# A change to a kernel

A Trainium2 kernel in raw Bass. Each change is traced through the code before it is run; then its result is given, and at the end why.

## The inputs

From the reference program:

~~~python
kernel_name = 'mk_dlrm_tower_d1_rec_r8_ea4f64'
~~~

The reference program's inputs, by name, type and shape:

~~~text
dense_ctx: float32 [1024, 16]
ids: int32 [1024, 32]
tbl_0: float32 [1000, 16]
tbl_1: float32 [12500, 16]
tbl_2: float32 [125000, 16]
tbl_3: float32 [12500, 16]
tbl_4: float32 [125000, 16]
tbl_5: float32 [1250, 16]
tbl_6: float32 [1000, 16]
tbl_7: float32 [1000, 16]
tbl_8: float32 [1250, 16]
tbl_9: float32 [125000, 16]
tbl_10: float32 [1000, 16]
tbl_11: float32 [12500, 16]
tbl_12: float32 [125000, 16]
tbl_13: float32 [125000, 16]
tbl_14: float32 [1000, 16]
tbl_15: float32 [1250, 16]
tbl_16: float32 [125000, 16]
tbl_17: float32 [12500, 16]
tbl_18: float32 [125000, 16]
tbl_19: float32 [12500, 16]
tbl_20: float32 [1000, 16]
tbl_21: float32 [12500, 16]
tbl_22: float32 [125000, 16]
tbl_23: float32 [125000, 16]
tbl_24: float32 [125000, 16]
tbl_25: float32 [1000, 16]
tbl_26: float32 [125000, 16]
tbl_27: float32 [1000, 16]
tbl_28: float32 [1250, 16]
tbl_29: float32 [1000, 16]
tbl_30: float32 [125000, 16]
tbl_31: float32 [12500, 16]
W_top1: float32 [208, 512]
b_top1: float32 [512]
W_top2: float32 [512, 256]
b_top2: float32 [256]
W_top3: float32 [256, 1]
L0_rec_W0: float32 [32, 32, 64]
L0_rec_W1: float32 [32, 64, 64]
L0_rec_W2: float32 [32, 64, 64]
~~~

## The kernel

This version passes the check below.

~~~python
from contextlib import ExitStack
import concourse.bass as bass
from concourse import mybir
F32 = mybir.dt.float32
I32 = mybir.dt.int32
U32 = mybir.dt.uint32
ALU = mybir.AluOpType
RELU = mybir.ActivationFunctionType.Relu
AX_X = mybir.AxisListType.X
B, M, D = 1024, 32, 16
K = 64
Q = 4
CHUNK = 512
PAIR = 2 * CHUNK
NP = B * D // PAIR
BC = CHUNK // D
GPP = 2 * BC // Q
HG = GPP // 2
T = M // Q
DVE_UNITS = 6
POOL_UNITS = 2
RING = 4
M_BUFS = 3
L0_UNITS = 2
PER_ITER = 2 * DVE_UNITS + L0_UNITS
F1, F2 = 512, 256
NCTX = 16
def build(nc, ids, limits, tables, wa, wb, w1, w2, wt1, bt1, wt2, bt2, wt3, dense, out):
    ctx = ExitStack()
    with ctx:
        def sb(name, shape, dt=F32):
            return ctx.enter_context(nc.sbuf_tensor(name, shape, dt))
        def pb(name, shape):
            return ctx.enter_context(nc.psum_tensor(name, shape, F32))
        def sem(name):
            return ctx.enter_context(nc.semaphore(name))
        x0_dram = nc.dram_tensor("x0_scratch", [NP, 2 * M, PAIR], F32).ap()
        ids_sb = sb("ids_sb", [128, NP * GPP], I32)
        lim_sb = sb("lim_sb", [128, 2])
        rows_sb = sb("rows_sb", [128, NP * GPP], U32)
        row_now = [sb(f"row_now{i}", [128, GPP], U32) for i in range(2)]
        gath = [sb(f"gath{i}", [128, GPP, D]) for i in range(2)]
        x_rep = sb("x_rep", [128, PAIR])
        x_rot = sb("x_rot", [128, 5, PAIR])
        m_rep = sb("m_rep", [128, M_BUFS * T, PAIR])
        wa_sb = sb("wa_sb", [128, 5, K])
        wb_sb = sb("wb_sb", [128, 4, K])
        w0_sb = sb("w0_sb", [128, 4, K])
        w_sb = [None, sb("w1_sb", [128, 2, T, K]), sb("w2_sb", [128, 2, T, K])]
        b1_sb = sb("b1_sb", [128, F1 // 128])
        b2_sb = sb("b2_sb", [128, F2 // 128])
        state = [sb(f"state{l}", [128, CHUNK]) for l in range(3)]
        z_sb = [sb(f"z{l}_sb", [128, NP, BC]) for l in range(3)]
        xb_pool = [sb(f"xb_pool{l}", [128, PAIR]) for l in range(2)]
        prod = sb("prod", [128, RING, 2, PAIR])
        prod16 = sb("prod16", [M, PAIR])
        prod_pool = sb("prod_pool", [128, POOL_UNITS, 2, PAIR])
        z01 = x_rot[:, 0, :]
        z2c = x_rot[0:K + NCTX, 1, :]
        wt2_sb = x_rot[:, 2, :].rearrange("p (c f) -> p c f", f=F2)
        wt1a = x_rot[:, 3, 0:F1]
        wt1b = x_rot[0:K + NCTX, 3, F1:2 * F1]
        wt3_sb = x_rot[:, 4, 0:F2 // 128]
        h1 = prod[:, 0:2, :, :].rearrange("p a b c -> p (a b) c")
        h2 = prod[:, 2, :, :]
        y_sb = prod[0:1, 3, 0, :]
        rep = [pb(f"rep{v}", [128, PAIR]) for v in range(2)]
        acc = [[pb("acc0", [128, CHUNK])] * 2, [pb(f"acc1_{i}", [128, CHUNK]) for i in range(2)],
               [pb("acc2", [128, CHUNK])] * 2]
        top = [rep[0][:, 0:CHUNK], rep[0][:, CHUNK:PAIR], rep[1][:, 0:CHUNK], rep[1][:, CHUNK:PAIR]]
        ids_in = sem("ids_in")
        w0_in = sem("w0_in")
        w1_in = sem("w1_in")
        w2_in = sem("w2_in")
        top_in = sem("top_in")
        rows_ready = sem("rows_ready")
        w0_summed = sem("w0_summed")
        w0_ready = sem("w0_ready")
        rows_staged = sem("rows_staged")
        gathered = [sem(f"gathered{i}") for i in range(2)]
        x0_stored = sem("x0_stored")
        x_in = sem("x_in")
        m_in = [sem(f"m_in{i}") for i in range(2)]
        unit_ready = sem("unit_ready")
        unit_used = sem("unit_used")
        p16_ready = sem("p16_ready")
        p16_used = sem("p16_used")
        pool_ready = sem("pool_ready")
        pool_used = sem("pool_used")
        rep_ready = sem("rep_ready")
        state_ready = [sem(f"state_ready{l}") for l in range(3)]
        z_ready = [sem(f"z_ready{l}") for l in range(3)]
        xb_ready = [sem(f"xb_ready{l}") for l in range(2)]
        sp_passed = sem("sp_passed")
        pool_passed = sem("pool_passed")
        z_in = [sem(f"z_in{i}") for i in range(2)]
        top_ready = sem("top_ready")
        top_read = sem("top_read")
        h2_ready = sem("h2_ready")
        y_done = sem("y_done")
        y_ready = sem("y_ready")
        out_done = sem("out_done")
        def after(eng, s, count):
            if isinstance(count, int) and count <= 0:
                return
            eng.wait_ge(s, count)
        def apart(eng, mark, s, count):
            eng.wait_ge(s, count)
            if not isinstance(count, int):
                eng.sem_inc(mark, 1)
        def units_before(p):
            if isinstance(p, int) and p == 0:
                return L0_UNITS
            return PER_ITER * p + L0_UNITS - DVE_UNITS - (L0_UNITS if isinstance(p, int) and p == NP else 0)
        def layer2_at(p):
            if isinstance(p, int) and p == NP:
                return 0
            return L0_AT if isinstance(p, int) and p == NP - 1 else L2_AT
        def slot_of(p, par, n):
            if isinstance(p, int):
                return (units_before(p) + n) % RING
            return (PER_ITER * par + L0_UNITS - DVE_UNITS + n) % RING
        def pool_before(p):
            return 0 if isinstance(p, int) and p == 0 else 2 * POOL_UNITS * p - POOL_UNITS
        L0_AT, L2_AT = DVE_UNITS, DVE_UNITS + L0_UNITS
        ORDER0 = T // 2
        assert 2 * PER_ITER % RING == 0
        def reps_before(p):
            if isinstance(p, int) and p == 0:
                return 2
            return 4 * p - (2 if isinstance(p, int) and p == NP else 0)
        def m_tiles(p, t, n):
            first = p % M_BUFS * T + t
            return m_rep[:, first:first + n, :] if isinstance(p, int) else m_rep[:, bass.ds(first, n), :]
        def pairs(eng, body, first, last):
            for p in range(first):
                body(p, p % 2, p // 2)
            with eng.Fori(first // 2, last // 2) as s:
                for par in range(2):
                    body(2 * s + par, par, s)
            for p in range(last, NP + 1):
                body(p, p % 2, p // 2)
        block = ctx.enter_context(nc.Block())
        @block.sync
        def _(sp):
            sp.dma_start(ids_sb[:, :], ids).then_inc(ids_in, 16)
            sp.dma_start(lim_sb[:, :], limits).then_inc(ids_in, 16)
            sp.dma_start(wa_sb[:, :, :], wa).then_inc(w0_in, 16)
            sp.dma_start(wb_sb[:, :, :], wb).then_inc(w0_in, 16)
            sp.dma_start(w_sb[1][:, :, :, :], w1).then_inc(w1_in, 16)
            sp.dma_start(w_sb[2][:, :, :, :], w2).then_inc(w2_in, 16)
            def store_x0(p, par, s):
                apart(sp, sp_passed, gathered[par], 16 * GPP * (s + 1))
                for q in range(Q):
                    dst = x0_dram[p, :, PAIR // Q * q:PAIR // Q * (q + 1)].rearrange("(again m) c -> m again c", again=2)
                    src = gath[par][M * q:M * q + M, :, :].rearrange("m g d -> m (g d)")
                    sp.dma_start(dst, src[:, None, :].to_broadcast([M, 2, PAIR // Q])).then_inc(x0_stored, 16)
                apart(sp, sp_passed, x0_stored, 64 * (p + 1))
            def load_x(p):
                for q in range(Q):
                    sp.dma_start(x_rep[M * q:M * q + M, :], x0_dram[p, 0:M, :]).then_inc(x_in, 16)
                    tiles = 5 if q == 0 else 4
                    rows = x0_dram[p, q:q + 1, :]
                    src = bass.AP(rows.tensor, rows.offset, [[PAIR, M], [Q * PAIR, tiles], [1, PAIR]])
                    sp.dma_start(x_rot[M * q:M * q + M, 0:tiles, :], src).then_inc(x_in, 16)
            def load_m(p, par):
                for q in range(Q):
                    first = p % M_BUFS * T
                    dst = m_rep[M * q:M * q + M, first:first + T, :] if isinstance(p, int) else \
                        m_rep[M * q:M * q + M, bass.ds(first, T), :]
                    rows = x0_dram[p, q:q + 1, :]
                    src = bass.AP(rows.tensor, rows.offset, [[0, M], [Q * PAIR, T], [1, PAIR]])
                    sp.dma_start(dst, src).then_inc(m_in[par], 16)
            store_x0(0, 0, 0)
            load_x(0)
            load_m(0, 0)
            store_x0(1, 1, 0)
            sp.wait_ge(unit_ready, L0_UNITS)
            sp.wait_ge(p16_ready, 1)
            load_x(1)
            def body(p, par, s):
                peeled = isinstance(p, int)
                if not peeled or p + 1 < NP:
                    if not peeled or p > 1:
                        apart(sp, sp_passed, unit_ready, units_before(p))
                        apart(sp, sp_passed, pool_ready, pool_before(p))
                    load_m(p + 1, 1 - par)
                if not peeled or p + 2 < NP:
                    store_x0(p + 2, par, s + 1)
                    apart(sp, sp_passed, unit_ready, units_before(p) + L2_AT)
                    apart(sp, sp_passed, p16_ready, p + 2)
                    load_x(p + 2)
            pairs(sp, body, 2, NP - 2)
            sp.wait_ge(unit_ready, units_before(NP - 2) + L2_AT)
            sp.wait_ge(p16_ready, NP)
            for src, dst in ((wt1[0:2 * K, :], wt1a), (wt1[2 * K:3 * K + NCTX, :], wt1b), (wt2, wt2_sb), (wt3, wt3_sb),
                             (bt1, b1_sb[:, :]), (bt2, b2_sb[:, :]), (dense, z2c[K:K + NCTX, :])):
                sp.dma_start(dst, src).then_inc(top_in, 16)
            for half in range(2):
                ps = slice(NP // 2 * half, NP // 2 * half + NP // 2)
                for l, dst in ((0, z01[0:K, :]), (1, z01[K:2 * K, :]), (2, z2c[0:K, :])):
                    sp.wait_ge(z_ready[l], ps.stop)
                    v = dst.rearrange("k (p a b) -> k p a b", a=2, b=BC)
                    for a in range(2):
                        sp.dma_start(v[:, ps, a, :], z_sb[l][K * a:K * a + K, ps, :]).then_inc(z_in[half], 16)
            sp.wait_ge(y_ready, 2)
            sp.dma_start(out.rearrange("b one -> one b"), y_sb).then_inc(out_done, 16)
            sp.wait_ge(out_done, 16)
        @block.gpsimd
        def _(pool):
            pool.wait_ge(rows_ready, 1)
            def stage(p, par):
                if isinstance(p, int):
                    src = rows_sb[:, GPP * p:GPP * p + GPP]
                else:
                    src = rows_sb[:, bass.ds(p * GPP, GPP)]
                nc.gpsimd.tensor_copy(row_now[par][:, :], src).then_inc(rows_staged, 1)
                apart(pool, pool_passed, rows_staged, p + 1)
            def gather(par, first, count):
                for g in range(first, first + count):
                    pool.indirect_dma_start(
                        out=gath[par][:, g, :], out_offset=None, in_=tables,
                        in_offset=bass.IndirectOffsetOnAxis(ap=row_now[par][:, g:g + 1], axis=0),
                    ).then_inc(gathered[par], 16)
            for p in range(2):
                stage(p, p)
                gather(p, 0, GPP)
            def products(l, p, number):
                apart(pool, pool_passed, xb_ready[l - 1], p + 1)
                for u in range(POOL_UNITS):
                    if not isinstance(number, int) or number + u - POOL_UNITS + 1 > 0:
                        apart(pool, pool_passed, pool_used, number + u - POOL_UNITS + 1)
                    nc.gpsimd.tensor_tensor(
                        prod_pool[:, u, :, :], m_tiles(p, T - 2 * POOL_UNITS + 2 * u, 2),
                        xb_pool[l - 1][:, None, :].to_broadcast([128, 2, PAIR]), ALU.mult,
                    ).then_inc(pool_ready, 1)
            def body(p, par, s):
                peeled = isinstance(p, int)
                if not peeled or p < NP:
                    apart(pool, pool_passed, m_in[par], 64 * (s + 1))
                    products(1, p, pool_before(p))
                if peeled and p == 0:
                    pool.wait_ge(x0_stored, 64)
                    stage(2, 0)
                    gather(0, 0, HG)
                if not peeled or p + 2 < NP:
                    gather(par, HG, HG)
                if not peeled or p > 0:
                    products(2, p - 1, pool_before(p) + (POOL_UNITS if not peeled or p < NP else 0))
                if not peeled or p + 3 < NP:
                    pool.wait_ge(x0_stored, 64 * (p + 2))
                    stage(p + 3, 1 - par)
                    gather(1 - par, 0, HG)
            pairs(pool, body, 2, NP - 4)
        @block.vector
        def _(dve):
            dve.wait_ge(ids_in, 32)
            nc.vector.tensor_scalar(rows_sb[:, :], ids_sb[:, :], lim_sb[:, 0:1], lim_sb[:, 1:2],
                                    ALU.min, ALU.add).then_inc(rows_ready, 1)
            dve.wait_ge(w0_in, 32)
            nc.vector.tensor_tensor(w0_sb[:, :, :], wa_sb[:, 0:4, :], wb_sb[:, :, :], ALU.add).then_inc(w0_summed, 1)
            dve.wait_ge(w0_summed, 1)
            nc.vector.tensor_copy(w0_sb[0:M, 0, :], wa_sb[0:M, 0, :]).then_inc(w0_ready, 1)
            def unit(number, slot, in0, in1):
                after(dve, unit_used, number - RING + 1)
                nc.vector.tensor_tensor(prod[:, slot, :, :], in0, in1[:, None, :].to_broadcast([128, 2, PAIR]),
                                        ALU.mult).then_inc(unit_ready, 1)
            def layer0(p, number, slot):
                dve.wait_ge(x_in, 128 * (p + 1))
                for u in range(L0_UNITS):
                    unit(number + u, (slot + u) % RING, x_rot[:, 2 * u:2 * u + 2, :], x_rep)
                after(dve, p16_used, p)
                nc.vector.tensor_tensor(prod16[:, :], x_rot[0:M, 4, :], x_rep[0:M, :], ALU.mult).then_inc(p16_ready, 1)
            def sum_d(l, p):
                dve.wait_ge(state_ready[l], p + 1)
                if isinstance(p, int):
                    dst = z_sb[l][:, p, :]
                else:
                    dst = z_sb[l][:, bass.ds(p, 1), :].rearrange("k o b -> k (o b)")
                nc.vector.tensor_reduce(out=dst, in_=state[l][:, :].rearrange("k (b d) -> k b d", d=D),
                                        op=ALU.add, axis=AX_X).then_inc(z_ready[l], 1)
            def layer(l, p, number, slot, reps, sums):
                dve.wait_ge(rep_ready, reps)
                for u in range(DVE_UNITS):
                    if u == ORDER0:
                        dve.wait_ge(rep_ready, reps + 1)
                    v, t = divmod(2 * u, T)
                    unit(number + u, (slot + u) % RING, m_tiles(p, t, 2), rep[v])
                    if u in sums:
                        sum_d(*sums[u])
            layer0(0, 0, 0)
            def body(p, par, s):
                peeled = isinstance(p, int)
                before = units_before(p)
                if not peeled or p < NP:
                    dve.wait_ge(m_in[par], 64 * (s + 1))
                    sums = {2: (0, p)}
                    if not peeled or p > 1:
                        sums[3] = (2, p - 2)
                    layer(1, p, before, slot_of(p, par, 0), reps_before(p) - 1, sums)
                elif p == NP:
                    sum_d(2, p - 2)
                if not peeled or p + 1 < NP:
                    layer0(p + 1, before + L0_AT, slot_of(p, par, L0_AT))
                if not peeled or p > 0:
                    at = layer2_at(p)
                    layer(2, p - 1, before + at, slot_of(p, par, at), reps_before(p) + 1, {1: (1, p - 1)})
            pairs(dve, body, 2, NP - 2)
            sum_d(2, NP - 1)
        @block.scalar
        def _(act):
            def relu_state(l, p, par):
                after(act, z_ready[l], p)
                nc.scalar.activation(state[l][:, :], acc[l][par][:, :], RELU).then_inc(state_ready[l], 1)
            def order0(l, par):
                for a in range(2):
                    for c in range(2):
                        last = nc.scalar.activation(rep[0][K * c:K * c + K, CHUNK * a:CHUNK * a + CHUNK],
                                                    acc[l][par][K * a:K * a + K, :], RELU)
                last.then_inc(rep_ready, 1)
            def order1(l, par, dst):
                for a in range(2):
                    for q in range(Q):
                        h = K * a + M * ((q + 1) % 2)
                        last = nc.scalar.activation(dst[M * q:M * q + M, CHUNK * a:CHUNK * a + CHUNK],
                                                    acc[l][par][h:h + M, :], RELU)
                return last
            act.wait_ge(p16_used, 1)
            order0(0, 0)
            order1(0, 0, xb_pool[0]).then_inc(xb_ready[0], 1)
            order1(0, 0, rep[1]).then_inc(rep_ready, 1)
            relu_state(0, 0, 0)
            def body(p, par, s):
                peeled = isinstance(p, int)
                before = units_before(p)
                if not peeled or p > 0:
                    act.wait_ge(unit_used, (units_before(p - 1) if peeled else before - PER_ITER) + DVE_UNITS)
                    if not peeled or p > 1:
                        act.wait_ge(pool_ready, pool_before(p))
                    order1(1, 1 - par, xb_pool[1]).then_inc(xb_ready[1], 1)
                    if not peeled or p < NP:
                        act.wait_ge(unit_ready, before + ORDER0)
                    else:
                        act.wait_ge(unit_ready, before)
                    order0(1, 1 - par)
                    if not peeled or p < NP:
                        act.wait_ge(unit_ready, before + DVE_UNITS)
                    order1(1, 1 - par, rep[1]).then_inc(rep_ready, 1)
                    relu_state(1, p - 1, 1 - par)
                if not peeled or p + 1 < NP:
                    act.wait_ge(p16_used, p + 2)
                    act.wait_ge(pool_ready, pool_before(p) + POOL_UNITS)
                    order1(0, par, xb_pool[0]).then_inc(xb_ready[0], 1)
                    if not peeled or p > 0:
                        act.wait_ge(unit_ready, before + L2_AT + ORDER0)
                    else:
                        act.wait_ge(unit_ready, before + ORDER0)
                    order0(0, par)
                    if not peeled or p > 0:
                        act.wait_ge(unit_ready, before + L2_AT + DVE_UNITS)
                    else:
                        act.wait_ge(unit_ready, before + DVE_UNITS)
                    order1(0, par, rep[1]).then_inc(rep_ready, 1)
                    relu_state(0, p + 1, par)
                if not peeled or p > 0:
                    act.wait_ge(unit_used, before + layer2_at(p) + DVE_UNITS)
                    relu_state(2, p - 1, par)
            pairs(act, body, 2, NP - 2)
            act.wait_ge(top_in, 7 * 16)
            g = 0
            for half in range(2):
                for mt in range(F1 // 128):
                    act.wait_ge(top_ready, g + 1)
                    nc.scalar.activation(h1[:, mt, CHUNK * half:CHUNK * half + CHUNK], top[g % 4], RELU,
                                         bias=b1_sb[:, mt:mt + 1]).then_inc(top_read, 1)
                    g += 1
            for half in range(2):
                for mt in range(F2 // 128):
                    act.wait_ge(top_ready, g + 1)
                    nc.scalar.activation(h2[:, mt, CHUNK * half:CHUNK * half + CHUNK], top[g % 4], RELU,
                                         bias=b2_sb[:, mt:mt + 1]).then_inc(top_read, 1)
                    g += 1
            for half in range(2):
                act.wait_ge(top_ready, g + 1)
                nc.scalar.copy(y_sb[:, CHUNK * half:CHUNK * half + CHUNK], top[g % 4][0:1, :]).then_inc(y_ready, 1)
                g += 1
        @block.tensor
        def _(pe):
            def add_tiles(bank, tiles, ws, start, stop):
                for i, w in enumerate(ws):
                    for a in range(2):
                        last = nc.tensor.matmul(bank[K * a:K * a + K, :], w,
                                                tiles[i][:, CHUNK * a:CHUNK * a + CHUNK],
                                                start=start and i == 0, stop=stop and i == len(ws) - 1)
                return last
            def layer0(p, number, slot):
                for u in range(L0_UNITS):
                    pe.wait_ge(unit_ready, number + u + 1)
                    add_tiles(acc[0][0], [prod[:, (slot + u) % RING, i, :] for i in range(2)],
                              [w0_sb[:, 2 * u + i, :] for i in range(2)], u == 0, False).then_inc(unit_used, 1)
                pe.wait_ge(p16_ready, p + 1)
                add_tiles(acc[0][0], [prod16[:, :]], [wa_sb[0:M, 4, :]], False, True).then_inc(p16_used, 1)
            def layer(l, bank, number, slot, pool_number):
                order = [0, 1, 2, 3, "p0", 4, "p1", 5]
                for k, u in enumerate(order):
                    first, final = k == 0, k == len(order) - 1
                    if isinstance(u, str):
                        u = int(u[1:])
                        pe.wait_ge(pool_ready, pool_number + u + 1)
                        t = T - 2 * POOL_UNITS + 2 * u
                        add_tiles(bank, [prod_pool[:, u, i, :] for i in range(2)],
                                  [w_sb[l][:, 1, t + i, :] for i in range(2)], first, final).then_inc(pool_used, 1)
                    else:
                        v, t = divmod(2 * u, T)
                        pe.wait_ge(unit_ready, number + u + 1)
                        add_tiles(bank, [prod[:, (slot + u) % RING, i, :] for i in range(2)],
                                  [w_sb[l][:, v, t + i, :] for i in range(2)], first, final).then_inc(unit_used, 1)
            pe.wait_ge(w0_ready, 1)
            layer0(0, 0, 0)
            pe.wait_ge(w1_in, 16)
            pe.wait_ge(w2_in, 16)
            def body(p, par, s):
                peeled = isinstance(p, int)
                before = units_before(p)
                if not peeled or p < NP:
                    after(pe, state_ready[1], p - 1)
                    layer(1, acc[1][par], before, slot_of(p, par, 0), pool_before(p))
                if not peeled or p + 1 < NP:
                    pe.wait_ge(state_ready[0], p + 1)
                    layer0(p + 1, before + L0_AT, slot_of(p, par, L0_AT))
                if not peeled or p > 0:
                    after(pe, state_ready[2], p - 1)
                    at = layer2_at(p)
                    layer(2, acc[2][0], before + at, slot_of(p, par, at),
                          pool_before(p) + (POOL_UNITS if not peeled or p < NP else 0))
            pairs(pe, body, 2, NP - 2)
            pe.wait_ge(top_in, 7 * 16)
            g = 0
            for half in range(2):
                pe.wait_ge(z_in[half], 6 * 16)
                cols = slice(CHUNK * half, CHUNK * half + CHUNK)
                for mt in range(F1 // 128):
                    f = slice(128 * mt, 128 * mt + 128)
                    after(pe, top_read, g - 3)
                    nc.tensor.matmul(top[g % 4], wt1a[:, f], z01[:, cols], start=True, stop=False)
                    nc.tensor.matmul(top[g % 4], wt1b[:, f], z2c[:, cols], start=False, stop=True).then_inc(top_ready, 1)
                    g += 1
            for half in range(2):
                cols = slice(CHUNK * half, CHUNK * half + CHUNK)
                for mt in range(F2 // 128):
                    pe.wait_ge(top_read, max(g - 3, (half + 1) * (F1 // 128)))
                    for kt in range(F1 // 128):
                        last = nc.tensor.matmul(top[g % 4], wt2_sb[:, kt, 128 * mt:128 * mt + 128], h1[:, kt, cols],
                                                start=kt == 0, stop=kt == F1 // 128 - 1)
                    last.then_inc(top_ready, 1)
                    g += 1
            for half in range(2):
                cols = slice(CHUNK * half, CHUNK * half + CHUNK)
                pe.wait_ge(top_read, 2 * (F1 // 128) + (half + 1) * (F2 // 128))
                for kt in range(F2 // 128):
                    last = nc.tensor.matmul(top[g % 4][0:1, :], wt3_sb[:, kt:kt + 1], h2[:, kt, cols],
                                            start=kt == 0, stop=kt == F2 // 128 - 1)
                last.then_inc(top_ready, 1)
                g += 1
def kernel(**inputs):
    import numpy as np
    import concourse.bacc as bacc
    from concourse.bass_utils import run_bass_kernel_spmd
    nc = bacc.Bacc("TRN2", target_bir_lowering=False, num_devices=1)
    tbls = [np.asarray(inputs[f"tbl_{f}"]) for f in range(M)]
    sizes = np.array([t.shape[0] for t in tbls])
    firsts = np.concatenate([[0], np.cumsum(sizes)[:-1]])
    h = np.arange(M)
    rot = (h[None, :] + np.arange(17)[:, None]) % M
    w0 = np.asarray(inputs["L0_rec_W0"])
    first_term = w0[h[None, :], rot]
    second_term = w0[rot[:16], h[None, :]]
    def quadrants(a):
        return a.reshape(-1, Q, M, K).transpose(1, 2, 0, 3).reshape(Q * M, -1, K)
    wa = np.zeros((Q * M, 5, K), np.float32)
    wa[:, 0:4] = quadrants(first_term[:16])
    wa[0:M, 4] = first_term[16]
    def by_tile(w):
        w = np.asarray(w).reshape(T, Q, 2, M, K).transpose(1, 3, 2, 0, 4)
        return np.stack([w[q][:, [q % 2, 1 - q % 2]] for q in range(Q)]).reshape(128, 2, T, K)
    def by_column(v, n):
        return np.asarray(v).reshape(n, 128).T
    ids = np.asarray(inputs["ids"]).reshape(NP, Q, GPP, M).transpose(1, 3, 0, 2).reshape(128, -1)
    args = {
        "ids": ids,
        "limits": np.tile(np.stack([sizes - 1, firsts], 1).astype(np.float32), (Q, 1)),
        "tables": np.concatenate(tbls, axis=0),
        "wa": wa,
        "wb": quadrants(second_term),
        "w1": by_tile(inputs["L0_rec_W1"]),
        "w2": by_tile(inputs["L0_rec_W2"]),
        "wt1": np.asarray(inputs["W_top1"]),
        "bt1": by_column(inputs["b_top1"], F1 // 128),
        "wt2": np.asarray(inputs["W_top2"]).reshape(F1 // 128, 128, F2).transpose(1, 0, 2),
        "bt2": by_column(inputs["b_top2"], F2 // 128),
        "wt3": by_column(inputs["W_top3"], F2 // 128),
        "dense": np.asarray(inputs["dense_ctx"]).T,
    }
    arrays, aps = {}, []
    for name, a in args.items():
        a = np.ascontiguousarray(a)
        arrays[f"in_{name}"] = a
        aps.append(nc.dram_tensor(f"in_{name}", a.shape, mybir.dt.from_np(a.dtype), kind="ExternalInput").ap())
    aps.append(nc.dram_tensor("out_y", (B, 1), F32, kind="ExternalOutput").ap())
    build(nc, *aps)
    r = run_bass_kernel_spmd(nc, [arrays], core_ids=[0])
    return r.results[0]["out_y"]
~~~

## The check

Each version is built for the chip and then run in the instruction-level simulator with its race detector on. The run must end, and the outputs must be finite and agree with the reference within bounds. A version can fail by a data race, a semaphore race, a deadlock, NaN or inf, wrong values, a read of memory that it has not written, or a refusal by the build. The simulator fills memory that was never written with NaN and refuses most reads of bytes that still belong to an earlier tile.

## Change 1, to the kernel above

~~~diff
--- before.py
+++ after.py
@@ -21,6 +21,7 @@
 POOL_UNITS = 2
 RING = 4
 M_BUFS = 3
+EDGE = 128
 L0_UNITS = 2
 PER_ITER = 2 * DVE_UNITS + L0_UNITS
 F1, F2 = 512, 256
@@ -41,7 +42,8 @@
         row_now = [sb(f"row_now{i}", [128, GPP], U32) for i in range(2)]
         gath = [sb(f"gath{i}", [128, GPP, D]) for i in range(2)]
         x_rep = sb("x_rep", [128, PAIR])
-        x_rot = sb("x_rot", [128, 5, PAIR])
+        x_rot = sb("x_rot", [128, 4, PAIR])
+        x16 = sb("x16", [2 * M, 2, CHUNK])
         m_rep = sb("m_rep", [128, M_BUFS * T, PAIR])
         wa_sb = sb("wa_sb", [128, 5, K])
         wb_sb = sb("wb_sb", [128, 4, K])
@@ -49,18 +51,18 @@
         w_sb = [None, sb("w1_sb", [128, 2, T, K]), sb("w2_sb", [128, 2, T, K])]
         b1_sb = sb("b1_sb", [128, F1 // 128])
         b2_sb = sb("b2_sb", [128, F2 // 128])
+        wt3_sb = sb("wt3_sb", [128, F2 // 128])
         state = [sb(f"state{l}", [128, CHUNK]) for l in range(3)]
         z_sb = [sb(f"z{l}_sb", [128, NP, BC]) for l in range(3)]
         xb_pool = [sb(f"xb_pool{l}", [128, PAIR]) for l in range(2)]
         prod = sb("prod", [128, RING, 2, PAIR])
-        prod16 = sb("prod16", [M, PAIR])
+        prod16 = sb("prod16", [2 * M, CHUNK])
         prod_pool = sb("prod_pool", [128, POOL_UNITS, 2, PAIR])
         z01 = x_rot[:, 0, :]
         z2c = x_rot[0:K + NCTX, 1, :]
         wt2_sb = x_rot[:, 2, :].rearrange("p (c f) -> p c f", f=F2)
         wt1a = x_rot[:, 3, 0:F1]
         wt1b = x_rot[0:K + NCTX, 3, F1:2 * F1]
-        wt3_sb = x_rot[:, 4, 0:F2 // 128]
         h1 = prod[:, 0:2, :, :].rearrange("p a b c -> p (a b) c")
         h2 = prod[:, 2, :, :]
         y_sb = prod[0:1, 3, 0, :]
@@ -79,6 +81,8 @@
         rows_staged = sem("rows_staged")
         gathered = [sem(f"gathered{i}") for i in range(2)]
         x0_stored = sem("x0_stored")
+        x_first = sem("x_first")
+        m_first = sem("m_first")
         x_in = sem("x_in")
         m_in = [sem(f"m_in{i}") for i in range(2)]
         unit_ready = sem("unit_ready")
@@ -87,6 +91,7 @@
         p16_used = sem("p16_used")
         pool_ready = sem("pool_ready")
         pool_used = sem("pool_used")
+        edge_ready = sem("edge_ready")
         rep_ready = sem("rep_ready")
         state_ready = [sem(f"state_ready{l}") for l in range(3)]
         z_ready = [sem(f"z_ready{l}") for l in range(3)]
@@ -129,9 +134,11 @@
             if isinstance(p, int) and p == 0:
                 return 2
             return 4 * p - (2 if isinstance(p, int) and p == NP else 0)
-        def m_tiles(p, t, n):
+        def edges_before(p):
+            return pool_before(p) // POOL_UNITS if isinstance(p, int) else 2 * p - 1
+        def m_tiles(p, t, n, lo=0, hi=PAIR):
             first = p % M_BUFS * T + t
-            return m_rep[:, first:first + n, :] if isinstance(p, int) else m_rep[:, bass.ds(first, n), :]
+            return m_rep[:, first:first + n, lo:hi] if isinstance(p, int) else m_rep[:, bass.ds(first, n), lo:hi]
         def pairs(eng, body, first, last):
             for p in range(first):
                 body(p, p % 2, p // 2)
@@ -156,13 +163,20 @@
                     src = gath[par][M * q:M * q + M, :, :].rearrange("m g d -> m (g d)")
                     sp.dma_start(dst, src[:, None, :].to_broadcast([M, 2, PAIR // Q])).then_inc(x0_stored, 16)
                 apart(sp, sp_passed, x0_stored, 64 * (p + 1))
+            def load_rotated(p, q, first, tiles, signal):
+                rows = x0_dram[p, q + Q * first:q + Q * first + 1, :]
+                src = bass.AP(rows.tensor, rows.offset, [[PAIR, M], [Q * PAIR, tiles], [1, PAIR]])
+                sp.dma_start(x_rot[M * q:M * q + M, first:first + tiles, :], src).then_inc(signal, 16)
+            def load_16(p, a):
+                rows = x0_dram[p, 0:1, CHUNK * a:CHUNK * a + CHUNK]
+                src = bass.AP(rows.tensor, rows.offset, [[PAIR, M], [M // 2 * PAIR, 2], [1, CHUNK]])
+                sp.dma_start(x16[M * a:M * a + M, :, :], src).then_inc(x_in, 16)
             def load_x(p):
                 for q in range(Q):
                     sp.dma_start(x_rep[M * q:M * q + M, :], x0_dram[p, 0:M, :]).then_inc(x_in, 16)
-                    tiles = 5 if q == 0 else 4
-                    rows = x0_dram[p, q:q + 1, :]
-                    src = bass.AP(rows.tensor, rows.offset, [[PAIR, M], [Q * PAIR, tiles], [1, PAIR]])
-                    sp.dma_start(x_rot[M * q:M * q + M, 0:tiles, :], src).then_inc(x_in, 16)
+                    load_rotated(p, q, 0, T // 2, x_in)
+                for a in range(2):
+                    load_16(p, a)
             def load_m(p, par):
                 for q in range(Q):
                     first = p % M_BUFS * T
@@ -172,8 +186,18 @@
                     src = bass.AP(rows.tensor, rows.offset, [[0, M], [Q * PAIR, T], [1, PAIR]])
                     sp.dma_start(dst, src).then_inc(m_in[par], 16)
             store_x0(0, 0, 0)
-            load_x(0)
-            load_m(0, 0)
+            for q in range(Q):
+                sp.dma_start(x_rep[M * q:M * q + M, :], x0_dram[0, 0:M, :]).then_inc(x_first, 16)
+                load_rotated(0, q, 0, 2, x_first)
+            for q in range(Q):
+                load_rotated(0, q, 2, 2, x_in)
+            for a in range(2):
+                load_16(0, a)
+            for t, signal in ((0, m_first), (T // 2, m_in[0])):
+                for q in range(Q):
+                    rows = x0_dram[0, Q * t + q:Q * t + q + 1, :]
+                    src = bass.AP(rows.tensor, rows.offset, [[0, M], [Q * PAIR, T // 2], [1, PAIR]])
+                    sp.dma_start(m_rep[M * q:M * q + M, t:t + T // 2, :], src).then_inc(signal, 16)
             store_x0(1, 1, 0)
             sp.wait_ge(unit_ready, L0_UNITS)
             sp.wait_ge(p16_ready, 1)
@@ -193,7 +217,7 @@
             pairs(sp, body, 2, NP - 2)
             sp.wait_ge(unit_ready, units_before(NP - 2) + L2_AT)
             sp.wait_ge(p16_ready, NP)
-            for src, dst in ((wt1[0:2 * K, :], wt1a), (wt1[2 * K:3 * K + NCTX, :], wt1b), (wt2, wt2_sb), (wt3, wt3_sb),
+            for src, dst in ((wt1[0:2 * K, :], wt1a), (wt1[2 * K:3 * K + NCTX, :], wt1b), (wt2, wt2_sb), (wt3, wt3_sb[:, :]),
                              (bt1, b1_sb[:, :]), (bt2, b2_sb[:, :]), (dense, z2c[K:K + NCTX, :])):
                 sp.dma_start(dst, src).then_inc(top_in, 16)
             for half in range(2):
@@ -230,27 +254,28 @@
                 for u in range(POOL_UNITS):
                     if not isinstance(number, int) or number + u - POOL_UNITS + 1 > 0:
                         apart(pool, pool_passed, pool_used, number + u - POOL_UNITS + 1)
+                    hi = PAIR - EDGE if u == POOL_UNITS - 1 else PAIR
                     nc.gpsimd.tensor_tensor(
-                        prod_pool[:, u, :, :], m_tiles(p, T - 2 * POOL_UNITS + 2 * u, 2),
-                        xb_pool[l - 1][:, None, :].to_broadcast([128, 2, PAIR]), ALU.mult,
+                        prod_pool[:, u, :, 0:hi], m_tiles(p, T - 2 * POOL_UNITS + 2 * u, 2, 0, hi),
+                        xb_pool[l - 1][:, None, 0:hi].to_broadcast([128, 2, hi]), ALU.mult,
                     ).then_inc(pool_ready, 1)
+            pool.wait_ge(x0_stored, 64)
+            stage(2, 0)
+            gather(0, 0, HG)
             def body(p, par, s):
                 peeled = isinstance(p, int)
                 if not peeled or p < NP:
                     apart(pool, pool_passed, m_in[par], 64 * (s + 1))
                     products(1, p, pool_before(p))
-                if peeled and p == 0:
-                    pool.wait_ge(x0_stored, 64)
-                    stage(2, 0)
-                    gather(0, 0, HG)
                 if not peeled or p + 2 < NP:
-                    gather(par, HG, HG)
+                    done = HG // 2 if peeled and p == 1 else HG
+                    gather(par, done, GPP - done)
                 if not peeled or p > 0:
                     products(2, p - 1, pool_before(p) + (POOL_UNITS if not peeled or p < NP else 0))
                 if not peeled or p + 3 < NP:
                     pool.wait_ge(x0_stored, 64 * (p + 2))
                     stage(p + 3, 1 - par)
-                    gather(1 - par, 0, HG)
+                    gather(1 - par, 0, HG // 2 if peeled and p == 0 else HG)
             pairs(pool, body, 2, NP - 4)
         @block.vector
         def _(dve):
@@ -266,11 +291,17 @@
                 nc.vector.tensor_tensor(prod[:, slot, :, :], in0, in1[:, None, :].to_broadcast([128, 2, PAIR]),
                                         ALU.mult).then_inc(unit_ready, 1)
             def layer0(p, number, slot):
-                dve.wait_ge(x_in, 128 * (p + 1))
+                first = isinstance(p, int) and p == 0
+                if first:
+                    dve.wait_ge(x_first, 128)
+                else:
+                    dve.wait_ge(x_in, 160 * p + 96)
                 for u in range(L0_UNITS):
+                    if first and u == 1:
+                        dve.wait_ge(x_in, 96)
                     unit(number + u, (slot + u) % RING, x_rot[:, 2 * u:2 * u + 2, :], x_rep)
                 after(dve, p16_used, p)
-                nc.vector.tensor_tensor(prod16[:, :], x_rot[0:M, 4, :], x_rep[0:M, :], ALU.mult).then_inc(p16_ready, 1)
+                nc.vector.tensor_tensor(prod16[:, :], x16[:, 0, :], x16[:, 1, :], ALU.mult).then_inc(p16_ready, 1)
             def sum_d(l, p):
                 dve.wait_ge(state_ready[l], p + 1)
                 if isinstance(p, int):
@@ -279,13 +310,24 @@
                     dst = z_sb[l][:, bass.ds(p, 1), :].rearrange("k o b -> k (o b)")
                 nc.vector.tensor_reduce(out=dst, in_=state[l][:, :].rearrange("k (b d) -> k b d", d=D),
                                         op=ALU.add, axis=AX_X).then_inc(z_ready[l], 1)
-            def layer(l, p, number, slot, reps, sums):
+            def edge(p, pool_number):
+                after(dve, pool_used, pool_number)
+                lo = PAIR - EDGE
+                nc.vector.tensor_tensor(prod_pool[:, POOL_UNITS - 1, :, lo:PAIR], m_tiles(p, T - 2, 2, lo, PAIR),
+                                        rep[1][:, None, lo:PAIR].to_broadcast([128, 2, EDGE]),
+                                        ALU.mult).then_inc(edge_ready, 1)
+            def layer(l, p, number, slot, reps, sums, pool_number):
                 dve.wait_ge(rep_ready, reps)
+                first_load = l == 1 and isinstance(p, int) and p == 0
                 for u in range(DVE_UNITS):
+                    if first_load and u == T // 4:
+                        dve.wait_ge(m_in[0], 64)
                     if u == ORDER0:
                         dve.wait_ge(rep_ready, reps + 1)
                     v, t = divmod(2 * u, T)
                     unit(number + u, (slot + u) % RING, m_tiles(p, t, 2), rep[v])
+                    if u == ORDER0:
+                        edge(p, pool_number)
                     if u in sums:
                         sum_d(*sums[u])
             layer0(0, 0, 0)
@@ -293,18 +335,23 @@
                 peeled = isinstance(p, int)
                 before = units_before(p)
                 if not peeled or p < NP:
-                    dve.wait_ge(m_in[par], 64 * (s + 1))
+                    if peeled and p == 0:
+                        dve.wait_ge(m_first, 64)
+                    else:
+                        dve.wait_ge(m_in[par], 64 * (s + 1))
                     sums = {2: (0, p)}
                     if not peeled or p > 1:
                         sums[3] = (2, p - 2)
-                    layer(1, p, before, slot_of(p, par, 0), reps_before(p) - 1, sums)
-                elif p == NP:
-                    sum_d(2, p - 2)
+                    layer(1, p, before, slot_of(p, par, 0), reps_before(p) - 1, sums, pool_before(p))
                 if not peeled or p + 1 < NP:
                     layer0(p + 1, before + L0_AT, slot_of(p, par, L0_AT))
                 if not peeled or p > 0:
                     at = layer2_at(p)
-                    layer(2, p - 1, before + at, slot_of(p, par, at), reps_before(p) + 1, {1: (1, p - 1)})
+                    sums = {1: (1, p - 1)}
+                    if peeled and p == NP:
+                        sums[4] = (2, p - 2)
+                    layer(2, p - 1, before + at, slot_of(p, par, at), reps_before(p) + 1, sums,
+                          pool_before(p) + (POOL_UNITS if not peeled or p < NP else 0))
             pairs(dve, body, 2, NP - 2)
             sum_d(2, NP - 1)
         @block.scalar
@@ -338,31 +385,34 @@
                     if not peeled or p > 1:
                         act.wait_ge(pool_ready, pool_before(p))
                     order1(1, 1 - par, xb_pool[1]).then_inc(xb_ready[1], 1)
-                    if not peeled or p < NP:
-                        act.wait_ge(unit_ready, before + ORDER0)
-                    else:
-                        act.wait_ge(unit_ready, before)
+                    made = before - DVE_UNITS if peeled and p == NP else before
+                    act.wait_ge(unit_ready, made + ORDER0)
                     order0(1, 1 - par)
-                    if not peeled or p < NP:
-                        act.wait_ge(unit_ready, before + DVE_UNITS)
+                    act.wait_ge(edge_ready, edges_before(p) + (0 if peeled and p == NP else 1))
+                    act.wait_ge(unit_ready, made + DVE_UNITS)
                     order1(1, 1 - par, rep[1]).then_inc(rep_ready, 1)
                     relu_state(1, p - 1, 1 - par)
                 if not peeled or p + 1 < NP:
                     act.wait_ge(p16_used, p + 2)
-                    act.wait_ge(pool_ready, pool_before(p) + POOL_UNITS)
-                    order1(0, par, xb_pool[0]).then_inc(xb_ready[0], 1)
-                    if not peeled or p > 0:
+                    if peeled and p == 0:
+                        act.wait_ge(unit_ready, before + DVE_UNITS)
+                        act.wait_ge(edge_ready, 1)
+                        order0(0, par)
+                        act.wait_ge(pool_ready, POOL_UNITS)
+                        order1(0, par, xb_pool[0]).then_inc(xb_ready[0], 1)
+                    else:
+                        act.wait_ge(pool_ready, pool_before(p) + POOL_UNITS)
+                        order1(0, par, xb_pool[0]).then_inc(xb_ready[0], 1)
                         act.wait_ge(unit_ready, before + L2_AT + ORDER0)
-                    else:
-                        act.wait_ge(unit_ready, before + ORDER0)
-                    order0(0, par)
-                    if not peeled or p > 0:
+                        order0(0, par)
+                        act.wait_ge(edge_ready, edges_before(p) + 2)
                         act.wait_ge(unit_ready, before + L2_AT + DVE_UNITS)
-                    else:
-                        act.wait_ge(unit_ready, before + DVE_UNITS)
                     order1(0, par, rep[1]).then_inc(rep_ready, 1)
                     relu_state(0, p + 1, par)
-                if not peeled or p > 0:
+                if peeled and p == NP:
+                    act.wait_ge(unit_used, before)
+                    relu_state(2, p - 2, 1 - par)
+                if not peeled or 0 < p != NP - 1:
                     act.wait_ge(unit_used, before + layer2_at(p) + DVE_UNITS)
                     relu_state(2, p - 1, par)
             pairs(act, body, 2, NP - 2)
@@ -399,13 +449,18 @@
                     add_tiles(acc[0][0], [prod[:, (slot + u) % RING, i, :] for i in range(2)],
                               [w0_sb[:, 2 * u + i, :] for i in range(2)], u == 0, False).then_inc(unit_used, 1)
                 pe.wait_ge(p16_ready, p + 1)
-                add_tiles(acc[0][0], [prod16[:, :]], [wa_sb[0:M, 4, :]], False, True).then_inc(p16_used, 1)
-            def layer(l, bank, number, slot, pool_number):
+                for a in range(2):
+                    last = nc.tensor.matmul(acc[0][0][K * a:K * a + K, :], wa_sb[M * a:M * a + M, 4, :],
+                                            prod16[M * a:M * a + M, :], start=False, stop=True)
+                last.then_inc(p16_used, 1)
+            def layer(l, bank, number, slot, pool_number, edges):
                 order = [0, 1, 2, 3, "p0", 4, "p1", 5]
                 for k, u in enumerate(order):
                     first, final = k == 0, k == len(order) - 1
                     if isinstance(u, str):
                         u = int(u[1:])
+                        if u == POOL_UNITS - 1:
+                            pe.wait_ge(edge_ready, edges)
                         pe.wait_ge(pool_ready, pool_number + u + 1)
                         t = T - 2 * POOL_UNITS + 2 * u
                         add_tiles(bank, [prod_pool[:, u, i, :] for i in range(2)],
@@ -424,7 +479,7 @@
                 before = units_before(p)
                 if not peeled or p < NP:
                     after(pe, state_ready[1], p - 1)
-                    layer(1, acc[1][par], before, slot_of(p, par, 0), pool_before(p))
+                    layer(1, acc[1][par], before, slot_of(p, par, 0), pool_before(p), edges_before(p) + 1)
                 if not peeled or p + 1 < NP:
                     pe.wait_ge(state_ready[0], p + 1)
                     layer0(p + 1, before + L0_AT, slot_of(p, par, L0_AT))
@@ -432,7 +487,8 @@
                     after(pe, state_ready[2], p - 1)
                     at = layer2_at(p)
                     layer(2, acc[2][0], before + at, slot_of(p, par, at),
-                          pool_before(p) + (POOL_UNITS if not peeled or p < NP else 0))
+                          pool_before(p) + (POOL_UNITS if not peeled or p < NP else 0),
+                          edges_before(p) + (2 if not peeled or p < NP else 1))
             pairs(pe, body, 2, NP - 2)
             pe.wait_ge(top_in, 7 * 16)
             g = 0
@@ -479,7 +535,7 @@
         return a.reshape(-1, Q, M, K).transpose(1, 2, 0, 3).reshape(Q * M, -1, K)
     wa = np.zeros((Q * M, 5, K), np.float32)
     wa[:, 0:4] = quadrants(first_term[:16])
-    wa[0:M, 4] = first_term[16]
+    wa[0:2 * M, 4] = np.tile(first_term[16], (2, 1))
     def by_tile(w):
         w = np.asarray(w).reshape(T, Q, 2, M, K).transpose(1, 3, 2, 0, 4)
         return np.stack([w[q][:, [q % 2, 1 - q % 2]] for q in range(Q)]).reshape(128, 2, T, K)
~~~

### Trace

1. Hunks in order.
- `EDGE = 128` is added.
- `x_rot` drops to 4 tiles. `x16` [64,2,512] and `wt3_sb` are new, and `prod16` becomes [64,512].
- New semaphores: `x_first`, `m_first`, `edge_ready`.
- `edges_before` is new; `m_tiles` gains column bounds.
- SP: `load_x` splits into rotated tiles and `load_16`. The pair-0 loads are unrolled over new semaphores. `wt3` goes to its own tensor.
- Pool: the second product unit stops at column 896. `stage(2,0)` and a gather move ahead of the bodies, and the gather split changes at p=0,1.
- DVE: `x_in` counts change, `edge` is added, and the first `m` wait is split. One `sum_d` moves into the last layer 2.
- ACT: waits around `rep` change, p=0 is reordered, and `relu_state(2, NP-2)` moves to p=NP.
- PE: two 32-row matmuls read `prod16`, and PE waits on `edge_ready`. Host: `wa` row block 4 is duplicated.

2. Constants: NP=16, GPP=16, HG=8, T=8, PER_ITER=14. `units_before`: 2, 10, 24, ..., 206 (p=15), 218 (p=16). `pool_before`: 0, 2, 6, ..., 62.

3. Do the `x_in` counts hold? Pair 0 puts 8 DMAs on `x_first` (128) and 4+2 on `x_in` (96). Each later `load_x` issues 8+2=10 DMAs, or 160. The wait `160 * p + 96` gives 256 at p=1 and 2496 at p=15, which are full totals. `load_x(1)` follows `p16_ready` 1, which DVE raises after its `x_in` 96 wait; `load_x(p + 2)` follows `p16_ready` p+2. No partial DMA mixture can satisfy a wait.

4. Are rows and tiles right? `load_rotated(0, q, 2, 2)` reads rows q+8+m+4i, at most 46 of 64. `load_16` puts row m in `x16[:,0]` and row m+16 in `x16[:,1]`, with column half a on partitions 32a. That is the old tile-4 product. `x16` is reloaded only after `p16_ready`, and its reader is the instruction that raises it.

5. PE reads `prod16[M * a:M * a + M, :]` with `wa_sb[M * a:M * a + M, 4, :]`, writing partitions 64a. Both operands start at 0 or 32, legal row positions. Host code fills `wa[0:2 * M, 4]`; `w0_ready` follows `w0_in`. Could the two row tiles collide in one PSUM bank? The Trainium skill's PSUM page reports the measured error for different row tiles in one bank and quadrant; here the outputs are quadrants 0–1 and 2–3. The same page also quotes the vendor, more broadly, against different row tiles in one bank at once, so a small doubt remains. The issue order and single increment on the last matmul are sound, because matmuls complete in program order.

6. First `m` load: `m_first` gets 64 for tiles 0–3, `m_in[0]` 64 for tiles 4–7. Pool reads tiles 4..7 after `m_in[0]` 64. DVE u=0,1 read tiles 0..3. At u=`T // 4`=2 it waits for `m_in[0]` before tile 4, and u=4,5 revisit tiles 0–3. Could `load_m(2, 0)` fill `m_in[0]` too early? SP first waits for `unit_ready` 10, past the DVE wait, and `gathered[0]` 512, whose last gathers Pool issues after its own `m_in[0]` wait. Ordered on both sides.

7. Gather split. Prologue: 8 for pair 2. Body 0 adds `gather(0, 8, 8)`, making 16, then stages pair 3 and gathers 4. Body 1 has `done`=4 and gathers 12, making 16, then 8 for pair 4; body 2 adds 8. `row_now[0]` and `gath[0]` are overwritten after `x0_stored` 64, meaning pair 0 was gathered and stored. That store needs only gathers already issued, so moving the wait earlier makes no cycle.

8. Edge values: Pool unit 1 covers tiles 6,7 columns 0:896 from `xb_pool`; `edge` covers tiles 6,7 columns 896:1024 from `rep[1]`. Both sources are `order1` of the same accumulator, and `rep_ready` reps+1 is waited at u=4 before the edge. One input is PSUM and one SBUF, legal on VectorE. The two engines write disjoint columns of `prod_pool`. Their strided spans interleave, so an exact access comparison is needed; the interleaved `x0_dram` stores, four unordered DMAs, are of the same form.

9. Edge reuse: `after(dve, pool_used, pool_number)`. L1(0): 0; L1(1): 2; L2(0): 4; L1(2): 6; L2(15): 62. Each equals all earlier pool uses, so the slot is free. PE waits `edge_ready`: L1(p) at 2p (1 at p=0), L2(p-1) at 2p+1, and 32 at NP. DVE's order is L1(0), L1(1), L2(0), L1(2), ..., L2(15): edge numbers 1,2,3,4,...,32. For p=1 the formula gives `edges_before(1)+1`=2, and L1(p) is generally 2p: matches.

10. Who overwrites what the edge reads? `rep[1]`: for L2(p-1), ACT waits `edges_before(p)+1`, the edge of L1(p). For L1(p+1) it waits +2, the edge of L2(p-1). At NP it waits 31, the edge of L2(14). At p=0 it waits 1. `m_rep`: `load_m(3)` takes buffer 0 after `unit_ready` 24, which includes unit 5 of L2(0), a later instruction than the edge on VectorE's FIFO; `order0` likewise signals only on its last activation. That holds.

11. ACT at p=0: `unit_ready` 8 and `edge_ready` 1, then `order0`, `pool_ready` 2, `xb_pool[0]`, `rep[1]`. The `rep_ready` sequence 3, 4 matches DVE's L1(1). At NP, `made`=212: 216 covers units 212..215 reading `rep[0]`, and 218 covers `rep[1]`.

12. Does the moved `relu_state(2, 14)` lock? ACT at NP writes `rep` for L2(15), runs `relu_state(1, 15)`, then waits `unit_used` 218, all earlier units. It raises `state_ready[2]` to 15, which PE awaits before L2(15). DVE fills four slots, and unit 4 awaits `unit_used` 219 from PE. The edge wait of 62 is met by then. Then `sums[4]` makes `z_ready[2]` 15 for `relu_state(2, 15)`. `relu_state(2, 14)` itself needs `z_ready[2]` 14, from L1(15) u=3. No cycle.

13. Does the edge wait lock elsewhere? L1(p) needs L2(p-2) consumed. PE needs `state_ready[2]`, ACT's body p-1, and Pool needs `xb_ready[1]`, from ACT earlier still. DVE had already issued all units of L2(p-2). PE places p1 after unit 4, where the edge also stands, so neither waits on unit 5.

14. Space: `x_rot` loses 4096 bytes and `x16` takes 4096, `prod16` halves, `wt3_sb` adds 8. It shrinks. `wt3_sb` is covered by `top_in` 112, still seven DMAs.

15. No failing place was found. The riskiest new access is DVE's edge in `prod_pool`, closed by `after(dve, pool_used, pool_number)` and PE's `edge_ready` wait. The residual doubts are the row-tile pair in one bank and the interleaved writes. The forecast is a pass.

Verdict before the run: it passes the check (chance of passing: 84 in 100).

### Result

The version passed the check.

## Why change 1 passed

A near version failed with a data race:

~~~text
PsumBankConflict: PSUM bank conflict (core 0): PE WRITE(acc0) and the earlier PE WRITE(acc0) both use PSUM bank 4, partitions 0-31, and nothing orders them: the earlier instruction is PE instruction #9 and engine PE is only synchronized with PE instructions through #0. PSUM collision: two Tensor Engine matmuls from different row tiles (stationary operands at SBUF partitions 0 and 32, tiling mode 32x64) write the same PSUM bank quadrant (partitions 0-63 and 0-63) without ordering. The PE array runs different row tiles of one tiling mode concurrently; on trn2 this is NRT error 1004 (PSUM_COLLISION) at 4 or more fp32 columns per matmul and silently wrong sums at 1-2 columns.
[cut]
~~~

From that version to this one (the hunks that bear on the fault; 5 others are left out):

~~~diff
--- before.py
+++ after.py
@@ -58,5 +57,5 @@
         xb_pool = [sb(f"xb_pool{l}", [128, PAIR]) for l in range(2)]
         prod = sb("prod", [128, RING, 2, PAIR])
-        prod16 = sb("prod16", [128, QUARTER])
+        prod16 = sb("prod16", [2 * M, CHUNK])
         prod_pool = sb("prod_pool", [128, POOL_UNITS, 2, PAIR])
         z01 = x_rot[:, 0, :]
@@ -169,13 +168,14 @@
                 src = bass.AP(rows.tensor, rows.offset, [[PAIR, M], [Q * PAIR, tiles], [1, PAIR]])
                 sp.dma_start(x_rot[M * q:M * q + M, first:first + tiles, :], src).then_inc(signal, 16)
-            def load_16(p, q):
-                rows = x0_dram[p, 0:1, QUARTER * q:QUARTER * q + QUARTER]
-                src = bass.AP(rows.tensor, rows.offset, [[PAIR, M], [M // 2 * PAIR, 2], [1, QUARTER]])
-                sp.dma_start(x16[M * q:M * q + M, :, :], src).then_inc(x_in, 16)
+            def load_16(p, a):
+                rows = x0_dram[p, 0:1, CHUNK * a:CHUNK * a + CHUNK]
+                src = bass.AP(rows.tensor, rows.offset, [[PAIR, M], [M // 2 * PAIR, 2], [1, CHUNK]])
+                sp.dma_start(x16[M * a:M * a + M, :, :], src).then_inc(x_in, 16)
             def load_x(p):
                 for q in range(Q):
                     sp.dma_start(x_rep[M * q:M * q + M, :], x0_dram[p, 0:M, :]).then_inc(x_in, 16)
                     load_rotated(p, q, 0, T // 2, x_in)
-                    load_16(p, q)
+                for a in range(2):
+                    load_16(p, a)
             def load_m(p, par):
                 for q in range(Q):
@@ -449,9 +450,7 @@
                               [w0_sb[:, 2 * u + i, :] for i in range(2)], u == 0, False).then_inc(unit_used, 1)
                 pe.wait_ge(p16_ready, p + 1)
-                for q in (0, 2, 1, 3):
-                    a, half = divmod(q, 2)
-                    last = nc.tensor.matmul(acc[0][0][K * a:K * a + K, QUARTER * half:QUARTER * half + QUARTER],
-                                            wa_sb[M * q:M * q + M, 4, :], prod16[M * q:M * q + M, :],
-                                            start=False, stop=half == 1)
+                for a in range(2):
+                    last = nc.tensor.matmul(acc[0][0][K * a:K * a + K, :], wa_sb[M * a:M * a + M, 4, :],
+                                            prod16[M * a:M * a + M, :], start=False, stop=True)
                 last.then_inc(p16_used, 1)
             def layer(l, bank, number, slot, pool_number, edges):
~~~

The easiest place to break was the `prod16` product on PE. The 1024 columns are split into two halves on partitions 0–31 and 32–63 of `prod16`, so two matmuls run from different row tiles, 0 and 32, into `acc0`. What keeps them apart is the output slice `acc[0][0][K * a:K * a + K, :]`: a=0 writes partitions 0–63 and a=1 writes 64–127, so no bank × quadrant is shared.

The near version cut the columns into four. Its `for q in (0, 2, 1, 3)` with `divmod(q, 2)` sent q=0 (stationary at 0) and q=1 (stationary at 32) to the same partitions 0–63, in disjoint columns of one bank. The message names that pattern: row tiles 0 and 32, mode 32x64, bank 4. The q=2 and q=3 matmuls, at 64 and 96, shared 64–127 in the same way; the message shown does not name them. Putting q=2 between did not order the pair.

The rule comes from the message and the Trainium skill's PSUM page, which measured the error for one bank × quadrant. That page also quotes the vendor more broadly, per bank; the checker applies the quadrant form, and the two-matmul version on a chip is not run.

The edge columns hold through `after(dve, pool_used, pool_number)` and PE's `edge_ready` wait.

The trace in hindsight. The forecast was right. Step 5 decided it: it asked about row tiles 0 and 32 in one bank and answered with disjoint quadrants, which is what separates this version from the near one.

Step 13 has two false attributions. "ACT's body p-1": PE's L2(p-2), in body p-1, waits for `state_ready[2]` p-2, which ACT raises in body p-2. "from ACT earlier still": the `xb_ready[1]` count p-1 is raised at the start of ACT's body p-1, later than that. Neither closes a cycle, so the conclusion stands.

The result settles, for the checker only, the row-tile pair of step 5 and the interleaved `prod_pool` writes of step 8. The vendor's wider wording about one bank stays open for the chip.

To carry over. When a short-contraction matmul is split over row tiles, list each matmul's stationary start partition and output partitions: on trn2, unordered matmuls from different row tiles of one tiling mode must not share a PSUM bank × quadrant, even in disjoint columns.
